# A change to a kernel

A Trainium2 kernel in raw Bass. Each change is traced through the code before it is run; then its result is given, and at the end why.

## The inputs

From the reference program:

~~~python
kernel_name = 'mk_gnn_preln_d2_gnn_r32_714f70'
~~~

The reference program's inputs, by name, type and shape:

~~~text
x: float32 [3125, 128]
src: int32 [53125]
dst: int32 [53125]
L0_gnn_W_in: float32 [128, 128]
L0_gnn_b_in: float32 [128]
L0_gnn_W1: float32 [128, 256]
L0_gnn_b1: float32 [256]
L0_gnn_W2: float32 [256, 128]
L0_gnn_b2: float32 [128]
L0_gnn_clearance: float32 [1]
L1_gnn_W1: float32 [128, 128]
L1_gnn_b1: float32 [128]
L1_gnn_W2: float32 [128, 128]
L1_gnn_b2: float32 [128]
~~~

## The kernel

This version passes the check below. Parts that the changes do not touch are left out, as marked.

~~~python
from contextlib import ExitStack
import concourse.bass as bass
from concourse import mybir
F32 = mybir.dt.float32
F16 = mybir.dt.float16
I32 = mybir.dt.int32
BF16 = mybir.dt.bfloat16
ALU = mybir.AluOpType
ACT = mybir.ActivationFunctionType
AX = mybir.AxisListType
NODES = 3125
P = 128
FULL = NODES // P
LAST = NODES - FULL * P
TILES = FULL + 1
SHORT = TILES - 1
STACK = 64
EDGES = 53125
FEAT = 128
HID = 256
STEPS = 12
DT = 0.5
EPS = 1e-5
GROUP_TILES = 4
GROUPS = [(0, 4), (4, 4), (8, 4), (12, 4), (16, 4), (21, 4), (20, 1)]
NG = len(GROUPS)
TAIL = NG - 1
SPANS = [(k0 * P, min(nt * P, NODES - k0 * P)) for k0, nt in GROUPS]
K_ORDER = [(k, g) for g, (k0, nt) in enumerate(GROUPS[:TAIL]) for k in range(k0, k0 + nt) if k != SHORT]
K_ORDER += [(SHORT, TAIL - 1), (GROUPS[TAIL][0], TAIL)]
K_FIRST = [e for e in K_ORDER if e[0] != SHORT] + [e for e in K_ORDER if e[0] == SHORT]
FIRST_BANK = [7, 6, 0, 1, 2, 6, 7]
HEAD = 2 * GROUP_TILES
LAST_HEAD = GROUP_TILES
WIN = 5
WINDOWS = NODES // WIN
WQ = 125
WCOLS = WINDOWS // WQ
WROW = TILES * WIN
SLOTS = 128
CHUNK = EDGES // WQ
BANK_WIN = 4
BANKS = 3
BATCH = BANKS * BANK_WIN
BATCHES = WINDOWS // BATCH
RUN = 2
EVERY = 4
TURN_AT = [2 + EVERY * g for g in range(NG)]
PROD_AT = [b + EVERY // 2 for b in TURN_AT]
LO_AT = [b + 4 for b in PROD_AT]
ENTRY_BATCHES = (LO_AT[-1] + 2) // 2 * 2
EARLY_FROM = LO_AT[0] + 2
EARLY_TILES = 2
EARLY_PARTS = [(0, FULL), (0, min(EARLY_TILES * (BATCHES - ENTRY_BATCHES), FULL))]
assert EARLY_FROM + FULL <= ENTRY_BATCHES
PACK = 4096
LANES = 32
BLOCK = NODES // 5
HALVES = [(0, 313), (313, BLOCK - 313)]
SUB = 5
TURNS = CHUNK // SUB
OPEN = 1
SCRATCH = TILES * FEAT + 512 + 128 + 1024 + 256 + 512
SPLIT_TOP = 14
LN_SCALE = 2.0**11
ROW_BOUND = 12.0
def gnn_kernel(nc, x, src, dst, W_in, b_in, W1, b1, W2, b2, clearance, G1, gb1, G2, gb2, out):
    ctx = ExitStack()
    with ctx:
        def sb(name, shape, dt):
            return ctx.enter_context(nc.sbuf_tensor(name, shape, dt))
        def sem(name):
            return ctx.enter_context(nc.semaphore(name))
        rdeg_dram = nc.dram_tensor("rdeg_scratch", (NODES,), F32).ap()
        dinv_dram = nc.dram_tensor("dinv_scratch", (NODES,), F32).ap()
        deg_dram = nc.dram_tensor("deg_scratch", (NODES,), F32).ap()
        packed_dram = nc.dram_tensor("packed_scratch", (EDGES,), I32).ap()
        x2_dram = nc.dram_tensor("x2_scratch", (NODES, FEAT), F32).ap()
        rest_dram = nc.dram_tensor("rest_scratch", (TILES, P, NODES), F16).ap()
        adj_flat = sb("adj", [P, TILES * NODES + 1], F16)
        adj = adj_flat[:, 0:TILES * NODES].rearrange("p (k d) -> p k d", k=TILES)
# ... lines 82 to 96 left out
        def col(n):
            at[0] += n
            return cols[:, at[0] - n:at[0]]
# ... lines 100 to 103 left out
        deg_sum = col(1)
        ones_col = col(1)
        total = col(1)
# ... lines 107 to 119 left out
        root = col(TILES)
# ... lines 121 to 150 left out
        key_r = half[:, o + 626:o + 626 + WINDOWS]
# ... lines 152 to 182 left out
        o = [0]
        def place(n, like=room):
            o[0] += n
            return like[:, o[0] - n:o[0]]
        e_in_d = place(CHUNK + 1, roomi)
        e_in_s = place(CHUNK, roomi)
        chunk_d = place(CHUNK + 2)
        first = place(1)
        thresholds = place(WINDOWS)
        past = place(WINDOWS)
        here = place(WINDOWS)
        packed = place(CHUNK, roomi)
        found = place(WCOLS)
        start_f = place(WCOLS)
        start_i = place(WCOLS, roomi)
        wfirst = place(WCOLS)
        wbase = place(WCOLS)
        junk = place(WCOLS * CHUNK).rearrange("p (g c) -> p g c", g=WCOLS)
        n = WCOLS * SLOTS
        wedge_i = place(n, roomi).rearrange("p (g e) -> p g e", g=WCOLS)
        wedge = place(n).rearrange("p (g e) -> p g e", g=WCOLS)
        tall, talli = adj_flat[:, :].bitcast(F32), adj_flat[:, :].bitcast(I32)
        edge_i = place(WINDOWS, talli)
        lane_i = place(WINDOWS, talli)
        row_i = place(WINDOWS, talli)
        ones16 = place(1, tall).bitcast(F16)
        o[0] += o[0] % 2
        steps16 = place((WIN + 1) * (WINDOWS + 1) // 2, tall).bitcast(F16)[:, 0:(WIN + 1) * WINDOWS].rearrange(
            "p (d q) -> p d q", d=WIN + 1)
        assert o[0] <= TILES * NODES // 2
        ps = ctx.enter_context(nc.psum_tensor("ps", [128, 8, 512], F32))
        ps_agg = [ps[:, 0, :], ps[:, 1, :], ps[:, 2, :]]
        ps_hid = [ps[:, 3, :], ps[:, 4, :]]
        ps_hid_tail = [ps[:, 7, 0:P], ps[:, 7, P:2 * P]]
        ps_out = [ps[:, 5, :], ps[:, 6, :]]
        s_x = [sem(f"x_loaded{g}") for g in range(NG)]
        s_w = sem("weights_loaded")
        s_dst = sem("destinations_loaded")
        s_src = sem("sources_loaded")
        s_decay = sem("clearance_loaded")
        s_b_in = sem("entry_weights_loaded")
# ... lines 224 to 226 left out
        s_const = sem("search_constants_made")
        s_ident = sem("identity_made")
        s_counts = sem("one_hot_counts_made")
        s_here = sem("chunk_choices_ready")
        s_packed = sem("packed_edges_ready")
        s_packed_out = sem("packed_edges_stored")
        s_chunk = sem("chunk_rows_ready")
        s_start = sem("window_starts_ready")
        s_wedges = [sem(f"window_edges_loaded{g}") for g in range(WCOLS)]
        s_keys = sem("window_edges_based")
        s_keysT = sem("window_edges_transposed")
        s_edge = sem("slot_edges_ready")
        s_bits = sem("slot_fields_ready")
        s_steps = sem("destination_steps_ready")
        s_counted = sem("destination_steps_summed")
        s_ln = sem("norm_factors_ready")
        s_deg = sem("degrees_counted")
        s_degsum = sem("degrees_summed")
        s_flag = sem("flag_ready")
# ... lines 246 to 318 left out
        def rows(t, dram, g):
            k0, nt = GROUPS[g]
            k1 = min(k0 + nt, FULL)
            pairs = [(t[:, k0:k1, :], dram[k0 * P:k1 * P, :].rearrange("(k p) f -> p k f", p=P))]
            if k0 + nt == TILES:
                pairs.append((t[0:LAST, SHORT, :], dram[FULL * P:NODES, :]))
            return pairs
        def parts(g):
            return 2 if sum(GROUPS[g]) == TILES else 1
        def tiles_of(t, g):
            k0, nt = GROUPS[g]
            return t[:, k0:k0 + nt, :].rearrange("p k f -> p (k f)")
        def window_layout(a):
            return a.rearrange("(g q d) -> q g d", g=WCOLS, q=WQ)
        @block.sync
        def _(sp):
# ... lines 335 to 339 left out
            sp.wait_ge(s_pad, 1)
            sp.dma_start(e_in_d[0:112, 0:CHUNK], d_v[0:112, :]).then_inc(s_dst, 16)
            sp.dma_start(e_in_d[112:WQ, 0:CHUNK], d_v[112:WQ, :]).then_inc(s_dst, 16)
            with nc.allow_non_contiguous_dma("the first edge of the next row of each"):
                sp.dma_start(e_in_d[0:WQ - 1, CHUNK:CHUNK + 1], d_next[:, 0:1]).then_inc(s_dst, 16)
            sp.dma_start(e_in_s[0:112, :], s_v_[0:112, :]).then_inc(s_src, 16)
            sp.dma_start(e_in_s[112:WQ, :], s_v_[112:WQ, :]).then_inc(s_src, 16)
# ... lines 347 to 353 left out
            def store_norms(done):
                sp.dma_start(window_layout(rdeg_dram), rdeg[0:WQ, :].rearrange("p (g d) -> p g d", g=WCOLS)
                             ).then_inc(done, 16)
                sp.dma_start(window_layout(dinv_dram), dinv[0:WQ, :].rearrange("p (g d) -> p g d", g=WCOLS)
                             ).then_inc(done, 16)
            def load_norm_columns(done):
                with nc.allow_non_contiguous_dma("a column of one float per node"):
                    sp.dma_start(dinv_col[:, 0:FULL], dinv_dram[0:FULL * P].rearrange("(k p) -> p k", p=P)
                                 ).then_inc(done, 16)
                    sp.dma_start(dinv_col[0:LAST, SHORT:TILES],
                                 dinv_dram[FULL * P:NODES].rearrange("(k p) -> p k", p=LAST)).then_inc(done, 16)
# ... lines 365 to 368 left out
            sp.wait_ge(s_dcol, 32)
            sp.wait_ge(s_flag, 1)
            missed = sp.value_load(flag[0:1, 0:1], min_val=0, max_val=1)
            with sp.If(missed != 0):
                sp.wait_ge(s_last[2], 1)
                sp.dma_start(e_raw.bitcast(I32), dst.rearrange("(p c) -> p c", c=CHUNK)).then_inc(g_in, 16)
                sp.dma_start(e_sk.bitcast(I32), src.rearrange("(p c) -> p c", c=CHUNK)).then_inc(g_in, 16)
                with sp.Fori(0, 5) as j:
                    with sp.Fori(0, TILES) as k:
# ... lines 378 to 388 left out
                sp.wait_ge(g_pair, 16)
                sp.dma_start(adj[STACK:P, SHORT, :], adj[0:STACK, SHORT, :]).then_inc(g_apair, 16)
                sp.wait_ge(g_norms, 1)
                store_norms(g_normso)
# ... lines 393 to 420 left out
        def _(pool):
# ... lines 422 to 425 left out
            nc.gpsimd.iota(chunk_d[:, CHUNK + 1:CHUNK + 2], pattern=[[0, 1]], base=0, channel_multiplier=CHUNK, **big)
            nc.gpsimd.iota(wfirst, pattern=[[WQ * WIN, WCOLS]], base=0, channel_multiplier=WIN, **big).then_inc(s_const, 1)
            nc.gpsimd.memset(ident[:, :], 0.0).then_inc(s_ident, 1)
            pool.wait_ge(s_ident, 1)
            nc.gpsimd.memset(ones16, 1.0)
            nc.gpsimd.memset(ones_col, 1.0)
            nc.gpsimd.affine_select(out=ident[:, :], in_=ident[:, :], compare_op=ALU.not_equal, fill=1.0,
                                    base=0, pattern=[[-1, P]], channel_multiplier=1).then_inc(s_ident, 1)
            nc.gpsimd.memset(lo[:, SHORT, :], 0.0)
            nc.gpsimd.memset(bias_ones, 1.0)
# ... lines 436 to 457 left out
            for g in range(WCOLS):
                pool.wait_ge(s_start, g + 1)
                nc.gpsimd.indirect_dma_start(
                    wedge_i[:, g, :], None, packed_dram.rearrange("(n o) -> n o", o=1),
                    bass.IndirectOffsetOnAxis(ap=start_i[:, g:g + 1], axis=0)).then_inc(s_wedges[g], 16)
            pool.wait_ge(s_ln, 1)
            for g, (k0, nt) in enumerate(GROUPS):
# ... lines 465 to 467 left out
                last.then_inc(s_y, 1)
            pool.wait_ge(s_flag, 1)
            missed = pool.value_load(flag[0:1, 0:1], min_val=0, max_val=1)
            with pool.If(missed != 0):
# ... lines 472 to 474 left out
                def stream_rest(turn, g):
                    c0, n = SPANS[g]
                    with pool.Fori(0, TILES) as k:
                        pool.wait_ge(s_restu, (turn * NG + g) * TILES + k + OPEN)
                        pool.dma_start(rest_tile[:, 0:n],
                                       rest_dram[bass.ds(k, 1), :, c0:c0 + n].rearrange("k p d -> p (k d)")
                                       ).then_inc(s_rest[g], 16)
                with pool.Fori(0, STEPS + 2) as t:
                    for g in range(NG):
                        stream_rest(t, g)
        @block.tensor
        def _(pe):
            for done in (*s_mm, g_done, s_restu, s_hid, s_out):
                pe.sem_inc(done, OPEN)
            pe.wait_ge(s_here, 1)
            for g in range(WCOLS):
                nc.tensor.matmul(ps[0:WQ, g, 0:CHUNK + 2], here[:, g * WQ:(g + 1) * WQ], chunk_d, start=True, stop=True
                                 ).then_inc(s_chunk, 1)
            pe.wait_ge(s_ident, 2)
            for g in range(WCOLS):
                pe.wait_ge(s_keys, g + 1)
                nc.tensor.transpose(ps[:, g, 0:WQ], wedge[:, g, :], ident[0:WQ, 0:WQ]).then_inc(s_keysT, 1)
            pe.wait_ge(s_steps, 1)
            for g in range(WCOLS):
                for d in range(WIN + 1):
                    mm = nc.tensor.matmul(ps[0:WQ, 6, g * (WIN + 1) + d:g * (WIN + 1) + d + 1],
                                          steps16[:, d, g * WQ:(g + 1) * WQ], ones16[:, 0:1], start=True, stop=True)
            mm.then_inc(s_counted, 1)
            def degree_total():
                pe.wait_ge(s_deg, 1)
                nc.tensor.matmul(ps[0:1, 6, 64:65], deg_sum[0:WQ, :], ones_col[0:WQ, :], start=True, stop=True
                                 ).then_inc(s_degsum, 1)
            def entry_transpose(g):
                k0, nt = GROUPS[g]
                pe.wait_ge(s_y, g + 1)
                if g == 0:
                    pe.wait_ge(s_flag, 1)
                else:
                    pe.wait_ge(s_upd, g)
                for i in range(nt):
                    mm = nc.tensor.transpose(ps[:, 6, i * P:(i + 1) * P], state[:, k0 + i, :], ident[:, :])
                mm.then_inc(s_yT, 1)
            def entry_product(g, part):
                k0, nt = GROUPS[g]
                if part == 1:
                    for i in range(nt // 2, nt):
                        mm = nc.tensor.matmul(ps[:, 6, i * FEAT:(i + 1) * FEAT], yT[g % 2][:, i, :], w_in[:, :],
                                              start=False, stop=(i == nt - 1))
                    mm.then_inc(s_e, 1)
                    return
                pe.wait_ge(s_b_in, 64)
                pe.wait_ge(s_terms, 1)
                pe.wait_ge(s_yTc, g + 1)
                nc.tensor.matmul(ps[:, 6, 0:nt * FEAT], bias_ones,
                                 bias_terms.rearrange("p (o f) -> p o f", o=1).broadcast_to((terms, nt, FEAT)),
                                 start=True, stop=False)
                for i in range(nt // 2):
                    nc.tensor.matmul(ps[:, 6, i * FEAT:(i + 1) * FEAT], yT[g % 2][:, i, :], w_in[:, :],
                                     start=False, stop=False)
            def window(buf, w, bank, place):
                b, i_ = w // RUN, w % RUN
                target = bank[:, 0:BANK_WIN * WROW].rearrange("p (k c) -> p k c", k=TILES)
                return nc.tensor.matmul(target[:, :, place * WIN:(place + 1) * WIN], Lb[buf][:, b, :, i_],
                                        Rb[buf][:, b, :, i_].rearrange("p (k d) -> p k d", d=WIN),
                                        start=True, stop=True)
            def multiply(u, i):
                pe.wait_ge(s_lr[u], i + 1)
                pe.wait_ge(s_ev[u], i + OPEN)
                for w in range(BATCH):
                    mm = window(u, w, ps[:, 3 * u + w // BANK_WIN, :], w % BANK_WIN)
                mm.then_inc(s_mm[u], 1)
            def first_sums(g, part):
                c0, n = SPANS[g]
                for at in range(*part):
                    k = K_FIRST[at][0]
                    for values in (hi, lo):
                        if values is hi or k != SHORT:
                            mm = nc.tensor.matmul(ps[:, FIRST_BANK[g], 0:n], values[:, k, :], adj[:, k, c0:c0 + n],
                                                  start=(at == 0 and values is hi), stop=(k == SHORT))
                return mm
            for b in range(ENTRY_BATCHES):
                multiply(b % 2, b // 2)
                if b == 1:
                    degree_total()
                if b in TURN_AT:
                    entry_transpose(TURN_AT.index(b))
                if b in PROD_AT:
                    entry_product(PROD_AT.index(b), 0)
                if b - 1 in PROD_AT:
                    entry_product(PROD_AT.index(b - 1), 1)
                if EARLY_FROM <= b < EARLY_FROM + FULL:
                    place = b - EARLY_FROM
                    pe.wait_ge(s_lo, K_FIRST[place][1] + 1)
                    first_sums(0, (place, place + 1))
            pe.wait_ge(s_lo, NG)
            for b in range(ENTRY_BATCHES, BATCHES):
                multiply(b % 2, b // 2)
                for place in range((b - ENTRY_BATCHES) * EARLY_TILES, (b - ENTRY_BATCHES + 1) * EARLY_TILES):
                    if place < FULL:
                        first_sums(1, (place, place + 1))
            pe.wait_ge(s_last[0], 1)
            pe.wait_ge(s_ev[0], BATCHES // 2 + OPEN)
            window(0, 0, ps[:, 0, :], 0).then_inc(s_last[1], 1)
            missed = pe.value_load(flag[0:1, 0:1], min_val=0, max_val=1)
            with pe.If(missed != 0):
                pe.wait_ge(s_last[2], 1)
                for g in range(2):
                    if EARLY_PARTS[g][1]:
                        c0, n = SPANS[g]
                        nc.tensor.matmul(ps[:, FIRST_BANK[g], 0:n], hi[:, 0, :], adj[:, 0, c0:c0 + n],
                                         start=False, stop=True)
                pe.wait_ge(g_conv, 1)
                def tile_sum(j, number, left):
                    first = (j * (TILES + 1) + number) * TURNS
                    pe.wait_ge(g_ready, first + 1)
                    for b, (c0, n) in enumerate(HALVES):
                        nc.tensor.matmul(ps[:, b, 0:n], g_zero, c625[:, c0:c0 + n], start=True, stop=False)
                    with pe.Fori(0, TURNS) as c:
                        pe.wait_ge(g_ready, first + c + 1)
                        for s in range(SUB):
                            for b, (c0, n) in enumerate(HALVES):
                                mm = nc.tensor.matmul(ps[:, b, 0:n], left(s), gR[:, s, c0:c0 + n],
                                                      start=False, stop=False)
                        mm.then_inc(g_done, 1)
                    for b, (c0, n) in enumerate(HALVES):
                        mm = nc.tensor.matmul(ps[:, b, 0:n], g_zero, c625[:, c0:c0 + n], start=False, stop=True)
                    mm.then_inc(g_tile, 1)
                with pe.Fori(0, 5) as j:
                    with pe.Fori(0, TILES) as k:
# ... lines 604 to 613 left out
            def add_rest(turn, g, bank, r):
                n = SPANS[g][1]
                pe.wait_ge(s_rest[g], (turn * TILES + r + 1) * 16)
                nc.tensor.matmul(bank, hi[:, bass.ds(r, 1), :].rearrange("p k f -> p (k f)"), rest_tile[:, 0:n],
                                 start=False, stop=False)
                nc.tensor.matmul(bank, lo[:, bass.ds(r, 1), :].rearrange("p k f -> p (k f)"), rest_tile[:, 0:n],
                                 start=False, stop=False).then_inc(s_restu, 1)
# ... lines 621 to 624 left out
                def product(values, k, is_first, is_last):
                    return nc.tensor.matmul(bank, values[:, k, :], adj[:, k, c0:c0 + n], start=is_first, stop=is_last)
# ... lines 627 to 651 left out
            def hidden(t, g):
                n = SPANS[g][1]
                pe.wait_ge(s_aggT, t * NG + g + 1 + OPEN)
                pe.wait_ge(s_gelu, t * 2 * NG + (2 * g if g < TAIL else 0) + OPEN)
                for h in range(2):
                    nc.tensor.matmul(ps_hid_tail[h] if g == TAIL else ps_hid[h][:, 0:n], w1[:, h * FEAT:(h + 1) * FEAT],
                                     agg[g == TAIL][:, 0:n], start=True, stop=True).then_inc(s_hid, 1)
            def outputs(t, g):
                nt = GROUPS[g][1]
                pe.wait_ge(s_gelu, t * 2 * NG + 2 * g + 2 + OPEN)
                pe.wait_ge(s_tanh, t * NG + (g if g < TAIL else 0) + OPEN)
                for i in range(nt):
                    for h in range(2):
                        mm = nc.tensor.matmul(ps_out[g == TAIL][:, i * FEAT:(i + 1) * FEAT],
                                              hid[g == TAIL][:, h, i * P:(i + 1) * P], w2[:, h, :],
                                              start=(h == 0), stop=(h == 1))
                mm.then_inc(s_out, 1)
            def step(t, last):
                for g in range(NG):
# ... lines 671 to 689 left out
                def rest_and_short(g):
                    c0, n = SPANS[g]
                    bank = ps[:, FIRST_BANK[g], 0:n]
                    with pe.If(missed != 0):
                        with pe.Fori(0, TILES) as r:
                            add_rest(0, g, bank, r)
                    first_sums(g, (FULL, TILES)).then_inc(s_agg, 1)
# ... lines 697 to 723 left out
            for layer in range(2):
                def product(g):
                    nt = GROUPS[g][1]
                    pe.wait_ge(c_aggT[layer], g + 1)
                    if 0 < g < TAIL:
                        pe.wait_ge(c_use[layer], g)
                    for i in range(nt):
                        mm = nc.tensor.matmul(ps_out[g == TAIL][:, i * FEAT:(i + 1) * FEAT],
                                              agg[g == TAIL][:, i * P:(i + 1) * P], wg[:, layer, :],
                                              start=True, stop=True)
                    mm.then_inc(c_out[layer], 1)
                if layer == 0:
                    pe.wait_ge(s_diag, 2)
                    for part in ((0, LAST_HEAD, 12), (1, 0, 12), (0, 12, 20), (1, 12, 20)):
                        edge_sums(STEPS, part[0], (c_hi[0], c_lo[0]), 0, part[1:])
                for g in range(NG):
# ... lines 740 to 743 left out
                    edge_sums(STEPS + layer, g, (c_hi[layer], c_lo[layer]), 0,
                              (20 if layer == 0 and g < 2 else 0, TILES)).then_inc(c_agg[layer], 1)
                    if g >= 1:
                        product(g - 1)
                    if layer == 0 and g == 3:
                        pe.wait_ge(s_sq, 1)
                        nc.tensor.matmul(ps[:, 7, 0:1], ones_all, top[:, 0:1], start=True, stop=True).then_inc(s_sqT, 1)
                product(TAIL)
        @block.scalar
        def _(act):
            def split_hi(group, state_count, factor):
                act.wait_ge(s_upd, state_count)
                nc.scalar.activation(tiles_of(hi, group), tiles_of(state, group), ACT.Copy, scale=factor
                                     ).then_inc(s_hi, 1)
            for done in (*s_ev, s_gelu, s_tanh):
                act.sem_inc(done, OPEN)
            with nc.allow_non_contiguous_dma("one float on every partition"):
                act.dma_start(decay, clearance.rearrange("(a f) -> a f", a=1).broadcast_to((128, 1))).then_inc(s_decay, 16)
            act.dma_start(w_in[:, :], W_in).then_inc(s_b_in, 16)
# ... lines 763 to 771 left out
                act.dma_start(bias[:, i + 1, :], b.rearrange("(a f) -> a f", a=1).broadcast_to((P, FEAT))
                              ).then_inc(s_w, 16)
            with nc.allow_non_contiguous_dma("a bias of 256 as two columns"):
                act.dma_start(b1c[:, :], b1.rearrange("(h p) -> p h", p=FEAT)).then_inc(s_w, 16)
            def slot_edges(g):
                act.wait_ge(s_keysT, g + 1)
                nc.scalar.activation(edge_i[:, g * WQ:(g + 1) * WQ], ps[:, g, 0:WQ], ACT.Relu).then_inc(s_edge, 1)
            def slot_keys(g):
                act.wait_ge(s_bits, g + 1)
                q = slice(g * WQ, (g + 1) * WQ)
                nc.scalar.activation(key_l[:, q], row_i[:, q], ACT.Copy)
                nc.scalar.activation(key_r[:, q], lane_i[:, q], ACT.Copy).then_inc(s_kc, 1)
            slot_edges(0)
            for g in range(1, WCOLS):
                slot_edges(g)
                slot_keys(g - 1)
            slot_keys(WCOLS - 1)
            act.wait_ge(s_var, 1)
            nc.scalar.activation(ln_a[:, :], ln_b[:, :], ACT.Sqrt).then_inc(s_std, 1)
            def entry_copy(g):
                nt = GROUPS[g][1]
                act.wait_ge(s_yT, g + 1)
                if g >= 2:
                    act.wait_ge(s_e, g - 1)
                nc.scalar.activation(yT[g % 2][:, 0:nt, :], ps[:, 6, 0:nt * P].rearrange("p (k f) -> p k f", f=P),
                                     ACT.Relu).then_inc(s_yTc, 1)
            def entry_tanh(g):
                act.wait_ge(s_e, g + 1)
                nc.scalar.activation(tiles_of(state, g), ps[:, 6, 0:GROUPS[g][1] * FEAT], ACT.Tanh).then_inc(s_upd, 1)
            def evict(u, i):
                act.wait_ge(s_mm[u], i + 1 + OPEN)
                nc.scalar.activation(
                    adj[:, :, bass.ds((i * 2 + u) * BATCH * WIN, BATCH * WIN)].rearrange(
                        "p k (b c) -> p b k c", b=BANKS),
                    ps[:, 3 * u:3 * u + 3, 0:BANK_WIN * WROW].rearrange(
                        "p b (k c) -> p b k c", k=TILES), ACT.Copy).then_inc(s_ev[u], 1)
            for b in range(ENTRY_BATCHES):
                evict(b % 2, b // 2)
                if b == 2:
                    act.wait_ge(s_deg1, 1)
                    nc.scalar.activation(root[0:WQ, :], root[0:WQ, :], ACT.Sqrt).then_inc(s_sqrt, 1)
                if b in TURN_AT:
                    entry_copy(TURN_AT.index(b))
                if b - 1 in PROD_AT:
                    entry_tanh(PROD_AT.index(b - 1))
                    split_hi(PROD_AT.index(b - 1), PROD_AT.index(b - 1) + 1, first_scale)
            with act.Fori(ENTRY_BATCHES // 2, BATCHES // 2) as i:
                for u in range(2):
                    evict(u, i)
            act.wait_ge(s_last[1], 1)
            nc.scalar.activation(
                adj[:, :, NODES - WIN:NODES],
                ps[:, 0, 0:BANK_WIN * WROW].rearrange("p (k c) -> p k c", k=TILES)[:, :, 0:WIN],
                ACT.Copy).then_inc(s_last[2], 1)
            act.wait_ge(s_last[2], 1)
            act.dma_start(adj[STACK:P, SHORT, :], adj[0:STACK, SHORT, :]).then_inc(s_pair, 16)
            def gelu(t, g):
                n = SPANS[g][1]
                act.wait_ge(s_out, t * NG + (g if g < TAIL else 0) + OPEN)
                for h in range(2):
                    act.wait_ge(s_hid, t * 2 * NG + 2 * g + (2 if g == TAIL else h + 1) + OPEN)
                    nc.scalar.activation(hid[g == TAIL][:, h, 0:n],
                                         ps_hid_tail[h] if g == TAIL else ps_hid[h][:, 0:n], ACT.Gelu,
                                         bias=b1c[:, h:h + 1], scale=now_unscale
                                         ).then_inc(s_gelu, 1)
            def tanh(t, g):
                n = GROUPS[g][1] * FEAT
                act.wait_ge(s_bias, t * NG + g + 1)
                act.wait_ge(s_upd, (t + 1) * NG + g)
                nc.scalar.activation(act_out[:, 0:n], ps_out[g == TAIL][:, 0:n], ACT.Tanh
                                     ).then_inc(s_tanh, 1)
            def next_hi(t, g):
                split_hi(g, (t + 1) * NG + g + 1, next_scale[:, :])
            def step(t, last):
                def norm_hi(g):
                    act.wait_ge(s_t, g + 1)
                    nc.scalar.activation(tiles_of(hi, g), tiles_of(state, g), ACT.Relu).then_inc(c_hi[0], 1)
# ... lines 849 to 897 left out
            with act.Fori(1, STEPS - 1) as t:
                step(t, False)
            step(STEPS - 1, True)
            act.wait_ge(s_top, 1)
            act.wait_ge(c_agg[0], NG)
# ... lines 903 to 907 left out
        def _(dve):
            chain = [0]
            def link(ins):
                chain[0] += 1
                ins.then_inc(s_v, 1)
                dve.wait_ge(s_v, chain[0])
            V = nc.vector
            for done in (g_kept, g_degk, s_aggT):
                dve.sem_inc(done, OPEN)
            dve.wait_ge(s_const, 1)
            link(V.tensor_scalar(wbase, wfirst, float(PACK), -float(P), ALU.mult, ALU.add))
            dve.wait_ge(s_dst, 48)
            link(V.tensor_copy(first, e_in_d[:, 0:1]))
            V.memset(first[0:1, :], -1.0)
            link(V.tensor_copy(chunk_d[:, 0:CHUNK + 1], e_in_d))
            dve.wait_ge(s_src, 32)
            V.scalar_tensor_tensor(out=packed, in0=e_in_d[:, 0:CHUNK], scalar=float(PACK), in1=e_in_s, op0=ALU.mult,
                                   op1=ALU.add).then_inc(s_packed, 1)
            link(V.tensor_scalar(past, thresholds, chunk_d[:, CHUNK:CHUNK + 1], None, ALU.is_gt))
            V.scalar_tensor_tensor(out=here, in0=thresholds, scalar=first, in1=past, op0=ALU.is_gt, op1=ALU.subtract
                                   ).then_inc(s_here, 1)
            for g in range(WCOLS):
                dve.wait_ge(s_chunk, g + 1)
                link(V.tensor_scalar(junk[:, g, :], ps[0:WQ, g, 0:CHUNK], wfirst[:, g:g + 1], 0.0, ALU.is_lt, ALU.add,
                                     accum_out=found[:, g:g + 1]))
                link(V.tensor_scalar(start_f[:, g:g + 1], found[:, g:g + 1], ps[0:WQ, g, CHUNK + 1:CHUNK + 2], 0.0,
                                     ALU.add, ALU.max))
                V.tensor_scalar(start_i[:, g:g + 1], start_f[:, g:g + 1], float(EDGES - SLOTS), None, ALU.min
                                ).then_inc(s_start, 1)
            dve.wait_ge(s_decay, 16)
            link(V.tensor_scalar(keep, decay, 0.0, -DT, ALU.max, ALU.mult))
            link(V.tensor_scalar(keep, keep, 1.0, None, ALU.add))
            V.tensor_scalar(now_keep, keep, 1 / DT, None, ALU.mult)
            link(V.scalar_tensor_tensor(out=decay, in0=keep, scalar=-1.0, in1=keep, op0=ALU.mult, op1=ALU.max))
            V.memset(bound[:, 0:1], 2.0)
            link(V.memset(pow2, 1.0 / (2 * DT)))
            link(V.tensor_tensor_scan(bound[:, 1:STEPS + 1], decay.broadcast_to((128, STEPS)), pow2[:, 1:STEPS + 1], 2.0,
                                      ALU.mult, ALU.add))
            def power_of_two(dst_, inverse, src_):
                link(V.tensor_scalar(dst_.bitcast(I32), src_.bitcast(I32), 0x7F800000, None, ALU.bitwise_and))
                link(V.tensor_scalar(inverse.bitcast(I32), dst_.bitcast(I32), -1.0, float(254 << 23),
                                     ALU.mult, ALU.add))
            power_of_two(pow2, scale, bound)
            link(V.tensor_scalar(scale, scale, 2.0**SPLIT_TOP, None, ALU.mult))
            V.tensor_scalar(first_scale, scale[:, 0:1], 1 / DT, None, ALU.mult)
            V.tensor_scalar(unscale, pow2, 2.0**-SPLIT_TOP * DT, None, ALU.mult).then_inc(s_tab, 1)
            mv = mean_var[:, :].rearrange("p (k s) -> p k s", s=2)
            def row_statistics(g):
                k0, nt = GROUPS[g]
                for k in range(k0, k0 + nt):
                    last_ = V.bn_stats(stats[:, k, :], state[:, k, :])
                return last_
            def variances():
                for k in range(TILES):
                    last_ = V.bn_aggr(mv[:, k, :], stats[:, k, :])
                link(last_)
                return V.tensor_scalar(ln_b[:, :], mv[:, :, 1], EPS, None, ALU.add)
            def key_group(g):
                dve.wait_ge(s_wedges[g], 16)
                V.tensor_scalar(wedge[:, g, :], wedge_i[:, g, :], wbase[:, g:g + 1], float(LANES * 1023), ALU.subtract,
                                ALU.min).then_inc(s_keys, 1)
            def key_fields(g):
                dve.wait_ge(s_edge, g + 1)
                q = slice(g * WQ, (g + 1) * WQ)
                V.tensor_scalar(row_i[:, q], edge_i[:, q], P - 1, None, ALU.bitwise_and)
                V.tensor_scalar(lane_i[:, q], edge_i[:, q], 7, None, ALU.arith_shift_right).then_inc(s_bits, 1)
            for g in range(NG):
                dve.wait_ge(s_x[g], 16 * parts(g))
                last = row_statistics(g)
                if g >= 2:
                    key_fields(g - 2)
                if 1 <= g <= WCOLS:
                    key_group(g - 1)
            link(last)
            variances().then_inc(s_var, 1)
            def degree_steps():
                dve.wait_ge(s_kc, WCOLS)
                for d in range(WIN + 1):
                    last_ = V.tensor_scalar(steps16[:, d, :], key_r, float(LANES * d + 1), None, ALU.is_ge)
                last_.then_inc(s_steps, 1)
            def degrees():
                dve.wait_ge(s_counted, 1)
                sums = ps[0:WQ, 6, 0:WCOLS * (WIN + 1)].rearrange("p (g d) -> p g d", d=WIN + 1)
                link(V.tensor_copy(root[0:WQ, :].rearrange("p (g d) -> p g d", d=WIN), sums[:, :, 1:WIN + 1]))
                link(V.tensor_tensor(deg[0:WQ, :].rearrange("p (g d) -> p g d", d=WIN), sums[:, :, 0:WIN],
                                     root[0:WQ, :].rearrange("p (g d) -> p g d", d=WIN), ALU.subtract))
                V.tensor_reduce(deg_sum[0:WQ, :], deg[0:WQ, :], AX.X, ALU.add).then_inc(s_deg, 1)
                V.tensor_scalar(root[0:WQ, :], deg[0:WQ, :], 1.0, None, ALU.add).then_inc(s_deg1, 1)
                link(V.tensor_scalar(rdeg[0:WQ, :], deg[0:WQ, :], 1.0, None, ALU.max))
                link(V.reciprocal(rdeg[0:WQ, :], rdeg[0:WQ, :]))
            def norm_factors():
                dve.wait_ge(s_std, 1)
                link(V.reciprocal(ln_a[:, :], ln_a[:, :]))
                V.scalar_tensor_tensor(out=ln_b[:, :], in0=mv[:, :, 0], scalar=-1.0, in1=ln_a[:, :], op0=ALU.mult,
                                       op1=ALU.mult).then_inc(s_ln, 1)
            def lo_of(group, values, factor):
                k0, nt = GROUPS[group]
                k1 = min(k0 + nt, FULL)
                op = ALU.max if factor is None else ALU.mult
                if k1 < k0 + nt:
                    V.scalar_tensor_tensor(out=hi[STACK:P, SHORT, :], in0=values[0:STACK, SHORT, :],
                                           scalar=0.0 if factor is None else factor[0:STACK, :],
                                           in1=hi[0:STACK, SHORT, :], op0=op, op1=ALU.subtract)
                return V.scalar_tensor_tensor(out=lo[:, k0:k1, :], in0=values[:, k0:k1, :],
                                              scalar=0.0 if factor is None else factor,
                                              in1=hi[:, k0:k1, :], op0=op, op1=ALU.subtract)
            def split_lo(group, hi_count, factor):
                dve.wait_ge(s_hi, hi_count)
                lo_of(group, state, factor).then_inc(s_lo, 1)
            def bias_of(row_, nt):
                return bias[:, row_:row_ + 1, :].broadcast_to((P, nt, FEAT))
            def one_hots(u, first_window, nw):
                b, w = max(nw // RUN, 1), min(nw, RUN)
                for buf, keys, counts in ((Lb[u], key_l, count_l), (Rb[u], key_r, count_r)):
                    m = buf.shape[2]
                    k_ = keys[:, bass.ds(first_window, nw)].rearrange("p (b o w) -> p b o w", o=1, w=w)
                    c_ = counts[:, :, 0:w].rearrange("p (o i) w -> p o i w", o=1)
                    last_ = V.tensor_tensor(buf[:, 0:b, :, 0:w], c_.broadcast_to((128, b, m, w)),
                                            k_.broadcast_to((128, b, m, w)), ALU.is_equal)
                return last_
            def batch(u, i):
                dve.wait_ge(s_mm[u], i + OPEN)
                one_hots(u, (i * 2 + u) * BATCH, BATCH).then_inc(s_lr[u], 1)
            dve.wait_ge(s_counts, 1)
            for b in range(ENTRY_BATCHES):
                dve.wait_ge(s_kc, min(b * BATCH + BATCH - 1, WINDOWS - 1) // WQ + 1)
                batch(b % 2, b // 2)
                if b == 0:
                    norm_factors()
                    degree_steps()
                if b == 1:
                    degrees()
                if b == 3:
                    dve.wait_ge(s_sqrt, 1)
                    V.reciprocal(dinv[0:WQ, :], root[0:WQ, :]).then_inc(s_norms, 1)
                if b == 2:
                    dve.wait_ge(s_degsum, 1)
                    link(V.tensor_copy(total[0:1, :], ps[0:1, 6, 64:65]))
                    V.tensor_scalar(flag[0:1, 0:1], total[0:1, :], float(EDGES), None, ALU.not_equal).then_inc(s_flag, 1)
                if b in LO_AT:
                    split_lo(LO_AT.index(b), LO_AT.index(b) + 1, first_scale)
            with dve.Fori(ENTRY_BATCHES // 2, BATCHES // 2) as i:
                for u in range(2):
                    batch(u, i)
            dve.wait_ge(s_mm[0], BATCHES // 2 + OPEN)
            one_hots(0, WINDOWS - 1, 1).then_inc(s_last[0], 1)
            missed = dve.value_load(flag[0:1, 0:1], min_val=0, max_val=1)
            with dve.If(missed != 0):
                dve.wait_ge(s_last[2], 1)
                dve.wait_ge(s_pair, 16)
# ... lines 1058 to 1065 left out
                def turns(j, number, with_left):
                    first_turn = (j * (TILES + 1) + number) * TURNS
                    with dve.Fori(0, TURNS) as c:
                        dve.wait_ge(g_conv, j * per_block + number + 2)
                        dve.wait_ge(g_done, first_turn + c + OPEN)
                        for s in range(SUB):
                            at_ = bass.ds(c * SUB + s, 1)
                            if with_left:
                                V.tensor_scalar(gL[:, s, :], c625[:, 0:128], e_sk[:, at_], None, ALU.is_equal)
                            last_ = V.tensor_scalar(gR[:, s, :], c625, e_dst[:, at_], None, ALU.is_equal)
                        last_.then_inc(g_ready, 1)
                    dve.wait_ge(g_tile, j * (TILES + 1) + number + 1)
                per_block = TILES + 2
                with dve.Fori(0, 5) as j:
                    V.tensor_copy(e_sk, e_src).then_inc(g_conv, 1)
                    with dve.Fori(0, TILES) as k:
# ... lines 1082 to 1091 left out
                        last.then_inc(g_kept, 1)
                        V.tensor_scalar(e_sk, e_sk, -float(P), None, ALU.add).then_inc(g_conv, 1)
                    turns(j, TILES, False)
                    dve.wait_ge(g_degs, (j + OPEN) * 16)
                    for b, (c0, n_) in enumerate(HALVES):
                        last = V.tensor_copy(g_deg[:, c0:c0 + n_], ps[0:1, b, 0:n_])
                    last.then_inc(g_degk, 1)
                    V.tensor_scalar(e_dst, e_dst, -float(BLOCK), None, ALU.add).then_inc(g_conv, 1)
                dve.wait_ge(g_degl, 16)
                number = [0]
                def then(ins):
                    number[0] += 1
                    ins.then_inc(g_chain, 1)
                    dve.wait_ge(g_chain, number[0])
# ... lines 1106 to 1123 left out
            def means(t, g, first=False):
                c0, n_ = SPANS[g]
                dve.wait_ge(s_agg, t * NG + g + 1)
                dve.wait_ge(s_hid, t * 2 * NG + (2 * g if g < TAIL else 0) + OPEN)
                source = ps[:, FIRST_BANK[g], :] if first else ps_agg[2 if g == TAIL else g % 2]
                V.tensor_tensor(agg[g == TAIL][:, 0:n_], source[:, 0:n_],
                                row[:, c0:c0 + n_], ALU.mult).then_inc(s_aggT, 1)
            def add_bias(t, g):
                nt = GROUPS[g][1]
                dve.wait_ge(s_out, t * NG + g + 1 + OPEN)
                p_ = ps_out[g == TAIL][:, 0:nt * FEAT].rearrange("p (k f) -> p k f", f=FEAT)
                V.tensor_tensor(p_, p_, bias_of(1, nt), ALU.add).then_inc(s_bias, 1)
            def update(t, g):
                n_ = GROUPS[g][1] * FEAT
                dve.wait_ge(s_tanh, t * NG + g + 1 + OPEN)
                V.scalar_tensor_tensor(out=tiles_of(state, g), in0=tiles_of(state, g), scalar=now_keep,
                                       in1=act_out[:, 0:n_], op0=ALU.mult, op1=ALU.add).then_inc(s_upd, 1)
            def next_lo(t, g):
                split_lo(g, (t + 1) * NG + g + 1, next_scale[:, :])
            def step_scales(t):
                dve.wait_ge(s_hi, (t + 1) * NG)
                dve.wait_ge(s_lo, (t + 1) * NG)
                V.tensor_scalar(now_unscale, unscale[:, bass.ds(t, 1)], 1.0, None, ALU.mult)
                V.tensor_scalar(next_scale, scale[:, bass.ds(t + 1, 1)], 1.0, None, ALU.mult).then_inc(s_now, 1)
# ... lines 1148 to 1174 left out
            def add_loops(g):
                k0, nt = GROUPS[g]
                k1 = min(k0 + nt, FULL)
                diag = adj_flat[:, k0 * span:k1 * span].rearrange("p (k r) -> p k r", r=span)[:, :, 0:P]
                last_ = V.tensor_tensor(diag, diag, ident[:, :].rearrange("p (o d) -> p o d", o=1).broadcast_to((P, k1 - k0, P)),
                                        ALU.add)
                if k1 < k0 + nt:
                    for p0 in (0, STACK):
                        corner = adj_flat[p0:p0 + LAST, FULL * span:FULL * span + LAST]
                        last_ = V.tensor_tensor(corner, corner, ident[p0:p0 + LAST, p0:p0 + LAST], ALU.add)
                last_.then_inc(s_diag, 1)
            def add_input(g):
                k0, nt = GROUPS[g]
# ... lines 1188 to 1199 left out
                for i in range(nt):
                    last_ = V.bn_aggr(mv[:, k0 + i, :], stats2[:, g % 3 * 4 + i, :])
                last_.then_inc(s_x2a, 1)
                dve.wait_ge(s_x2a, g + 1)
            def row_factors(k0, k1):
# ... lines 1205 to 1217 left out
            def norm_rows(g):
                k0, nt = GROUPS[g]
                dve.wait_ge(s_fac, 1 if g < 3 else 2 if g < 5 else 3)
                dve.wait_ge(s_x2o[g], 16 * parts(g))
                for k in range(k0, k0 + nt):
                    last_ = V.tensor_scalar(state[:, k, :], state[:, k, :], ln_a[:, k:k + 1], ln_b[:, k:k + 1],
                                            ALU.mult, ALU.add)
                last_.then_inc(s_t, 1)
            def norm_lo(g):
                dve.wait_ge(s_t, g + 1)
                dve.wait_ge(c_hi[0], g + 1)
                lo_of(g, state, None).then_inc(c_lo[0], 1)
# ... lines 1230 to 1299 left out
            for layer in range(2):
                def scaled(g):
                    c0, n_ = SPANS[g]
                    dve.wait_ge(c_agg[layer], g + 1)
                    if layer == 0:
                        dve.wait_ge(s_dinv[g], 16)
                    if 0 < g < TAIL:
                        dve.wait_ge(c_out[layer], g)
                    V.tensor_tensor(agg[g == TAIL][:, 0:n_], ps_agg[2 if g == TAIL else g % 2][:, 0:n_],
                                    row[:, c0:c0 + n_], ALU.mult).then_inc(c_aggT[layer], 1)
                def rows_out(g):
# ... lines 1311 to 1318 left out
                    if layer == 0:
# ... lines 1320 to 1322 left out
                        V.scalar_tensor_tensor(out=state[:, k0:k0 + nt, :], in0=a_, scalar=0.0, in1=d_,
                                               op0=ALU.max, op1=ALU.mult).then_inc(s_z, 1)
                        dve.wait_ge(s_z, g + 1)
                    else:
# ... lines 1327 to 1331 left out
                def next_layer_lo(g):
                    dve.wait_ge(c_hi[1], g + 1)
                    lo_of(g, state, top[:, 2:3]).then_inc(c_lo[1], 1)
# ... lines 1335 to 1367 left out
_INS = ["x", "src", "dst", "L0_gnn_W_in", "L0_gnn_b_in", "L0_gnn_W1", "L0_gnn_b1", "L0_gnn_W2", "L0_gnn_b2",
        "L0_gnn_clearance", "L1_gnn_W1", "L1_gnn_b1", "L1_gnn_W2", "L1_gnn_b2"]
_OUTS = [((NODES, FEAT), "float32")]
def kernel(**inputs):
# ... lines 1372 to 1377 left out
    for name in _INS:
        a = _np.ascontiguousarray(inputs[name])
        arrays[f"in_{name}_dram"] = a
        args.append(nc.dram_tensor(f"in_{name}_dram", a.shape, _mybir.dt.from_np(a.dtype), kind="ExternalInput").ap())
    for i, (shape, dtype) in enumerate(_OUTS):
        dt = _mybir.dt.from_np(_np.dtype(dtype))
        args.append(nc.dram_tensor(f"out_{i}_dram", shape, dt, kind="ExternalOutput").ap())
# ... lines 1385 to 1389 left out
~~~

## The check

Each version is built for the chip and then run in the instruction-level simulator with its race detector on. The run must end, and the outputs must be finite and agree with the reference within bounds. A version can fail by a data race, a semaphore race, a deadlock, NaN or inf, wrong values, a read of memory that it has not written, or a refusal by the build. The simulator fills memory that was never written with NaN and refuses most reads of bytes that still belong to an earlier tile.

## Change 1, to the kernel above

~~~diff
--- before.py
+++ after.py
@@ -207,8 +207,7 @@
         row_i = place(WINDOWS, talli)
         ones16 = place(1, tall).bitcast(F16)
         o[0] += o[0] % 2
-        steps16 = place((WIN + 1) * (WINDOWS + 1) // 2, tall).bitcast(F16)[:, 0:(WIN + 1) * WINDOWS].rearrange(
-            "p (d q) -> p d q", d=WIN + 1)
+        steps16 = [adj[:, 20 + 2 * (d // 3), WINDOWS * (2 + d % 3):WINDOWS * (3 + d % 3)] for d in range(WIN + 1)]
         assert o[0] <= TILES * NODES // 2
         ps = ctx.enter_context(nc.psum_tensor("ps", [128, 8, 512], F32))
         ps_agg = [ps[:, 0, :], ps[:, 1, :], ps[:, 2, :]]
@@ -494,22 +493,21 @@
             for g in range(WCOLS):
                 pe.wait_ge(s_keys, g + 1)
                 nc.tensor.transpose(ps[:, g, 0:WQ], wedge[:, g, :], ident[0:WQ, 0:WQ]).then_inc(s_keysT, 1)
-            pe.wait_ge(s_steps, 1)
-            for g in range(WCOLS):
-                for d in range(WIN + 1):
-                    mm = nc.tensor.matmul(ps[0:WQ, 6, g * (WIN + 1) + d:g * (WIN + 1) + d + 1],
-                                          steps16[:, d, g * WQ:(g + 1) * WQ], ones16[:, 0:1], start=True, stop=True)
-            mm.then_inc(s_counted, 1)
+            def degree_counts():
+                pe.wait_ge(s_steps, 1)
+                for g in range(WCOLS):
+                    for d in range(WIN + 1):
+                        mm = nc.tensor.matmul(ps[0:WQ, 7, g * (WIN + 1) + d:g * (WIN + 1) + d + 1],
+                                              steps16[d][:, g * WQ:(g + 1) * WQ], ones16[:, 0:1], start=True, stop=True)
+                mm.then_inc(s_counted, 1)
             def degree_total():
                 pe.wait_ge(s_deg, 1)
-                nc.tensor.matmul(ps[0:1, 6, 64:65], deg_sum[0:WQ, :], ones_col[0:WQ, :], start=True, stop=True
+                nc.tensor.matmul(ps[0:1, 7, 64:65], deg_sum[0:WQ, :], ones_col[0:WQ, :], start=True, stop=True
                                  ).then_inc(s_degsum, 1)
             def entry_transpose(g):
                 k0, nt = GROUPS[g]
                 pe.wait_ge(s_y, g + 1)
-                if g == 0:
-                    pe.wait_ge(s_flag, 1)
-                else:
+                if g >= 1:
                     pe.wait_ge(s_upd, g)
                 for i in range(nt):
                     mm = nc.tensor.transpose(ps[:, 6, i * P:(i + 1) * P], state[:, k0 + i, :], ident[:, :])
@@ -555,6 +553,8 @@
             for b in range(ENTRY_BATCHES):
                 multiply(b % 2, b // 2)
                 if b == 1:
+                    degree_counts()
+                if b == 4:
                     degree_total()
                 if b in TURN_AT:
                     entry_transpose(TURN_AT.index(b))
@@ -564,6 +564,8 @@
                     entry_product(PROD_AT.index(b - 1), 1)
                 if EARLY_FROM <= b < EARLY_FROM + FULL:
                     place = b - EARLY_FROM
+                    if place == 0:
+                        pe.wait_ge(s_flag, 1)
                     pe.wait_ge(s_lo, K_FIRST[place][1] + 1)
                     first_sums(0, (place, place + 1))
             pe.wait_ge(s_lo, NG)
@@ -781,6 +783,8 @@
                 q = slice(g * WQ, (g + 1) * WQ)
                 nc.scalar.activation(key_l[:, q], row_i[:, q], ACT.Copy)
                 nc.scalar.activation(key_r[:, q], lane_i[:, q], ACT.Copy).then_inc(s_kc, 1)
+            act.wait_ge(s_ident, 2)
+            nc.scalar.activation(root[:, 0:1], ones_col, ACT.Sqrt)
             slot_edges(0)
             for g in range(1, WCOLS):
                 slot_edges(g)
@@ -807,7 +811,7 @@
                         "p b (k c) -> p b k c", k=TILES), ACT.Copy).then_inc(s_ev[u], 1)
             for b in range(ENTRY_BATCHES):
                 evict(b % 2, b // 2)
-                if b == 2:
+                if b == 4:
                     act.wait_ge(s_deg1, 1)
                     nc.scalar.activation(root[0:WQ, :], root[0:WQ, :], ACT.Sqrt).then_inc(s_sqrt, 1)
                 if b in TURN_AT:
@@ -926,14 +930,6 @@
             link(V.tensor_scalar(past, thresholds, chunk_d[:, CHUNK:CHUNK + 1], None, ALU.is_gt))
             V.scalar_tensor_tensor(out=here, in0=thresholds, scalar=first, in1=past, op0=ALU.is_gt, op1=ALU.subtract
                                    ).then_inc(s_here, 1)
-            for g in range(WCOLS):
-                dve.wait_ge(s_chunk, g + 1)
-                link(V.tensor_scalar(junk[:, g, :], ps[0:WQ, g, 0:CHUNK], wfirst[:, g:g + 1], 0.0, ALU.is_lt, ALU.add,
-                                     accum_out=found[:, g:g + 1]))
-                link(V.tensor_scalar(start_f[:, g:g + 1], found[:, g:g + 1], ps[0:WQ, g, CHUNK + 1:CHUNK + 2], 0.0,
-                                     ALU.add, ALU.max))
-                V.tensor_scalar(start_i[:, g:g + 1], start_f[:, g:g + 1], float(EDGES - SLOTS), None, ALU.min
-                                ).then_inc(s_start, 1)
             dve.wait_ge(s_decay, 16)
             link(V.tensor_scalar(keep, decay, 0.0, -DT, ALU.max, ALU.mult))
             link(V.tensor_scalar(keep, keep, 1.0, None, ALU.add))
@@ -951,6 +947,14 @@
             link(V.tensor_scalar(scale, scale, 2.0**SPLIT_TOP, None, ALU.mult))
             V.tensor_scalar(first_scale, scale[:, 0:1], 1 / DT, None, ALU.mult)
             V.tensor_scalar(unscale, pow2, 2.0**-SPLIT_TOP * DT, None, ALU.mult).then_inc(s_tab, 1)
+            for g in range(WCOLS):
+                dve.wait_ge(s_chunk, g + 1)
+                link(V.tensor_scalar(junk[:, g, :], ps[0:WQ, g, 0:CHUNK], wfirst[:, g:g + 1], 0.0, ALU.is_lt, ALU.add,
+                                     accum_out=found[:, g:g + 1]))
+                link(V.tensor_scalar(start_f[:, g:g + 1], found[:, g:g + 1], ps[0:WQ, g, CHUNK + 1:CHUNK + 2], 0.0,
+                                     ALU.add, ALU.max))
+                V.tensor_scalar(start_i[:, g:g + 1], start_f[:, g:g + 1], float(EDGES - SLOTS), None, ALU.min
+                                ).then_inc(s_start, 1)
             mv = mean_var[:, :].rearrange("p (k s) -> p k s", s=2)
             def row_statistics(g):
                 k0, nt = GROUPS[g]
@@ -983,11 +987,11 @@
             def degree_steps():
                 dve.wait_ge(s_kc, WCOLS)
                 for d in range(WIN + 1):
-                    last_ = V.tensor_scalar(steps16[:, d, :], key_r, float(LANES * d + 1), None, ALU.is_ge)
+                    last_ = V.tensor_scalar(steps16[d], key_r, float(LANES * d + 1), None, ALU.is_ge)
                 last_.then_inc(s_steps, 1)
             def degrees():
                 dve.wait_ge(s_counted, 1)
-                sums = ps[0:WQ, 6, 0:WCOLS * (WIN + 1)].rearrange("p (g d) -> p g d", d=WIN + 1)
+                sums = ps[0:WQ, 7, 0:WCOLS * (WIN + 1)].rearrange("p (g d) -> p g d", d=WIN + 1)
                 link(V.tensor_copy(root[0:WQ, :].rearrange("p (g d) -> p g d", d=WIN), sums[:, :, 1:WIN + 1]))
                 link(V.tensor_tensor(deg[0:WQ, :].rearrange("p (g d) -> p g d", d=WIN), sums[:, :, 0:WIN],
                                      root[0:WQ, :].rearrange("p (g d) -> p g d", d=WIN), ALU.subtract))
@@ -1034,15 +1038,15 @@
                 batch(b % 2, b // 2)
                 if b == 0:
                     norm_factors()
+                if b == 1:
                     degree_steps()
-                if b == 1:
+                if b == 3:
                     degrees()
-                if b == 3:
+                if b == 6:
                     dve.wait_ge(s_sqrt, 1)
                     V.reciprocal(dinv[0:WQ, :], root[0:WQ, :]).then_inc(s_norms, 1)
-                if b == 2:
                     dve.wait_ge(s_degsum, 1)
-                    link(V.tensor_copy(total[0:1, :], ps[0:1, 6, 64:65]))
+                    link(V.tensor_copy(total[0:1, :], ps[0:1, 7, 64:65]))
                     V.tensor_scalar(flag[0:1, 0:1], total[0:1, :], float(EDGES), None, ALU.not_equal).then_inc(s_flag, 1)
                 if b in LO_AT:
                     split_lo(LO_AT.index(b), LO_AT.index(b) + 1, first_scale)
~~~

### Trace

1. Hunks in order.
- `steps16` becomes six slices of `adj`: k=20 and 22, columns 1250 to 3125.
- PE: the count matmuls become `degree_counts()`, reading `steps16[d]` and writing bank 7. `degree_total` also writes bank 7. `entry_transpose(0)` loses its `s_flag` wait.
- PE loop: counts at b==1, total at b==4, and an `s_flag` wait before the first early sum.
- ACT: a new wait `s_ident` 2 and a Sqrt of `ones_col` into `root[:, 0:1]`; the root Sqrt moves from b==2 to b==4.
- DVE: the window-start search moves below the decay tables; `degree_steps` goes to b==1, `degrees` to b==3, and `dinv`, `total` and `flag` to b==6. PSUM reads use bank 7.

2. Shapes of `steps16`. WINDOWS=625. For d=0..2, k=20 and columns are 1250:1875, 1875:2500, 2500:3125; for d=3..5 the same columns at k=22. The last ends at 3125=NODES, so all are in bounds. Each is [128,625] F16, and the lhsT slice is [128,125] against `ones16` [128,1], giving [125,1]. Some starts are odd element counts (62500+1875=64375). The Trainium skill's SBUF page asks only for a multiple of the element size, 2 bytes here. Legal.

3. Do these bytes overlap the scratch in `adj`? The `place` offsets in words: 426+425+427+1=1279; +1875=3154; +425=3579; +25=3604; +2125=5729; +1280=7009; +1875=8884; `ones16` is word 8884. The new slices start at F16 element 63750, word 31875. No placed scratch reaches them. The aliases in the left-out allocation lines are not visible, and nothing is guessed about them.

4. Does an eviction destroy `steps16` or `ones16` before `degree_counts` reads them? Evictions now start while the counts are pending, since `multiply(0)` and `multiply(1)` precede them. Batch b writes columns 60b to 60b+60 of every k. Batches 0 and 1 write 0 to 120. `ones16` is F16 element 17768, which is k=5, column 2143, written by batch 35. `steps16` starts at column 1250, first touched by batch 20 (1200 to 1260). Eviction 20 waits for `s_mm[0]` of batch 20, issued on PE after `degree_counts`, and the tensor-engine page says matmuls complete in program order. Later trips, up to batch 51 and the last window, come after that. Disjoint until then, ordered afterwards.

5. The counts used to stand before `multiply(0)`, so PE implicitly waited for `s_kc` 5 through `s_steps`. Does `multiply(0)` now overwrite banks 0 to 2 while ACT still reads the wedge transposes? Batch 0 needs only `s_kc` 1. But DVE runs `key_fields(0..4)` for g=2..6 before it, and each does `dve.wait_ge(s_edge, g + 1)`, reaching 5. All five `slot_edges` reads of banks 0 to 4 are therefore complete before `s_lr[0]` rises. Closed by that wait.

6. The same question for scratch under eviction 0 (columns 0 to 60 of every k). `row_i` and `lane_i` are read by `slot_keys`; the part under eviction 0 is in `lane_i` of group 1, and `slot_keys(1)` stands on ACT before `slot_edges(4)`, whose `s_edge` DVE awaits before `s_lr`, hence before `s_mm` and the eviction. `edge_i` is read by `key_fields`, before `s_lr`, hence before `s_mm` and the eviction. `wedge` is read by PE before `multiply(0)`. `key_r` lies in `half`, which every later batch reads while `adj` fills. No reader of the placed scratch remains except `ones16`, settled above.

7. Bank 7. Counts use columns 0 to 29, total column 64. Each matmul is a one-shot `start=True`, so clearing bits across the bank loses no data. Does PE write the total while DVE reads the counts? `degrees` links both PSUM reads before `tensor_reduce(...).then_inc(s_deg, 1)`, and PE waits `s_deg` 1. Does the early sum in bank 7 (`FIRST_BANK[0]`) meet the read of the total? EARLY_FROM = LO_AT[0]+2 = 10; at place 0 PE waits `s_flag` 1, raised after the linked copy of `total`. That sum starts with `start=True`. Ordered.

8. Bank 6 without the removed wait. `entry_transpose(0)` at b=2 is now its first printed user; the old wait protected a DVE read that has moved to bank 7. `s_y` 1 still guards `state`. Later groups still wait for `s_upd`. PE's later `value_load(flag)` follows the new wait at b=10. DVE's own load of `flag` follows `s_mm` waits for batches past 10, so it is ordered through PE.

9. Deadlock walk.
- DVE b=0: batch, norm factors (needs `s_std`). b=1: batch, then `degree_steps` with `s_kc` 5, which ACT gives before any eviction; `s_steps` rises.
- PE b=0, 1: multiplies with `s_ev` already at OPEN, then counts; `s_counted` rises.
- DVE b=2 and 3 need `s_mm` 2, met by multiplies 0 and 1; `degrees` gets `s_counted`, raising `s_deg` and `s_deg1`.
- PE b=2: transpose 0; ACT b=2: eviction and copy. PE b=4: multiply, total with `s_deg` from DVE b=3, then the first product half.
- ACT b=4: evict(0,2) needs `s_mm[0]` 4, then `s_deg1`; `s_sqrt` rises.
- DVE b=6: `batch(0, 3)` needs `s_mm[0]` 4, from PE b=4; `s_sqrt` and `s_degsum` both come from b=4. `s_flag` rises.
- PE b=10 finds `s_flag`. LO_AT starts at 8 and needs `s_hi` 1 from ACT b=5.
No cycle. The last entry batch is 33; places run 0 to 23 over b=10 to 33, unchanged.

10. The ACT Sqrt. Who writes `ones_col`? Pool's memset, ahead of the `affine_select` that lifts `s_ident` to 2. Each Q7 core takes instructions in turn and completion needs all eight, so `s_ident` 2 covers that memset. Pool's printed path to it waits only on its own first increment. The write to `root[:, 0:1]` and DVE's later copy into `root`: `slot_keys` raises `s_kc` afterwards on ACT's strict FIFO, and DVE waits `s_kc` 5 before `degrees`. The full `root[0:WQ]` is then overwritten, so the dummy 1.0 cannot survive into `dinv`. Partitions 125 to 127 are not read by the printed lines.

11. DVE's moved search. Its inputs are banks 0 to 4 and `wfirst`; the next writers of those banks are the wedge transposes, behind `s_keys`, still later on DVE. `s_decay` comes from ACT's opening DMA, with no dependence on the search. `link` counts in program order, so its values stay consistent, and `start_i` is still made before the `s_wedges` waits.

12. The root chain: `deg` is linked, then root = deg+1 raises `s_deg1`, ACT takes the Sqrt, and DVE inverts after `s_sqrt`. `rdeg` is linked before `s_norms`. SP's `s_norms` consumer is partly left out; the delay from b=3 to b=6 depends on no product there. Values are unchanged.

13. Nothing found fails. The riskiest new access is `steps16` inside `adj` while evictions run; the eviction column range with `act.wait_ge(s_mm[u], i + 1 + OPEN)` closes it. The bank 7 reuse is closed by the new `s_flag` wait. The remaining doubt is aliases in left-out allocations. The forecast is a pass.

Verdict before the run: it passes the check (chance of passing: 88 in 100).

### Result

The version passed the check. It also gave the right result on a Trainium2 chip.

## Why change 1 passed

A near version failed with a data race:

~~~text
RaceCondition: Single-core race (core 0)
WRITE(adj) without proper synchronization with prior op WRITE(adj) which is DVE instruction #108, but this WRITE is only synchronized with DVE instructions through #102.
Prior Instruction I-5476 : DVE TensorScalarPtr out=[dt.float16@adj_set+18397:[[78126, 128], [1, 625]]] in=[dt.float16@scratch_set+7204:[[11264, 128], [1, 625]], 33] op0=AluOpType.is_ge reverse0=False op1=AluOpType.bypass reverse1=False apply_transpose=False is_tensor_scalar_addr=False is_scalar_tensor_tensor=False is_tensor_tensor_scan=False negate_second_output=False 
[cut]
~~~

From that version to this one:

~~~diff
--- before.py
+++ after.py
@@ -208,6 +208,5 @@
         ones16 = place(1, tall).bitcast(F16)
         o[0] += o[0] % 2
-        steps16 = place((WIN + 1) * (WINDOWS + 1) // 2, tall).bitcast(F16)[:, 0:(WIN + 1) * WINDOWS].rearrange(
-            "p (d q) -> p d q", d=WIN + 1)
+        steps16 = [adj[:, 20 + 2 * (d // 3), WINDOWS * (2 + d % 3):WINDOWS * (3 + d % 3)] for d in range(WIN + 1)]
         assert o[0] <= TILES * NODES // 2
         ps = ctx.enter_context(nc.psum_tensor("ps", [128, 8, 512], F32))
@@ -500,5 +499,5 @@
                     for d in range(WIN + 1):
                         mm = nc.tensor.matmul(ps[0:WQ, 7, g * (WIN + 1) + d:g * (WIN + 1) + d + 1],
-                                              steps16[:, d, g * WQ:(g + 1) * WQ], ones16[:, 0:1], start=True, stop=True)
+                                              steps16[d][:, g * WQ:(g + 1) * WQ], ones16[:, 0:1], start=True, stop=True)
                 mm.then_inc(s_counted, 1)
             def degree_total():
@@ -989,5 +988,5 @@
                 dve.wait_ge(s_kc, WCOLS)
                 for d in range(WIN + 1):
-                    last_ = V.tensor_scalar(steps16[:, d, :], key_r, float(LANES * d + 1), None, ALU.is_ge)
+                    last_ = V.tensor_scalar(steps16[d], key_r, float(LANES * d + 1), None, ALU.is_ge)
                 last_.then_inc(s_steps, 1)
             def degrees():
~~~

Evictions are where this could break most easily. PE now issues `multiply(0)` and `multiply(1)` before `degree_counts()`, so ACT may evict batches 0 and 1 while DVE writes `steps16` and PE reads it. Batch b fills columns 60b to 60b+60 of every k in `adj`, so these two fill columns 0 to 120.

The line that keeps it right is the new `steps16`: k=20 and 22, columns 1250 to 3125. Batch 20 is the first to touch them, and its matmuls follow the counts on PE, where matmuls complete in program order (a skill page).

The near version kept the old placement at F16 element 17772. Slice d=1 starts at 18397, as the message prints, and ends at 19022. Row k=6 starts at 18750, so that slice covers its columns 0 to 272, of which batches 0 and 1 overwrite 0 to 120. The other WRITE is cut, but counting DVE's printed instructions gives #102 for the second one-hot of `batch(0, 0)`, #106 for that of `batch(1, 0)` and #108 for slice d=1, so it is `evict(0, 0)`; `evict(1, 0)` would be synchronized through #106. `evict(0, 0)` waits only for matmuls fed by the one-hots of `batch(0, 0)`, which DVE issued before `degree_steps`, matching "only synchronized with DVE instructions through #102".

In the kernel before the change the counts preceded `multiply(0)`, so every eviction came after them. The deciding rule comes from the code and the message: nothing orders an early eviction with `degree_steps`, so their columns must be disjoint.

The trace in hindsight. Step 4 decided it: it set the columns of the early evictions against `steps16` and `ones16`, then used PE order for batch 20 and later. Its numbers recount correctly, including `ones16` at element 17768, k=5, column 2143, batch 35. Steps 3, 10 and 12 touch left-out lines: the aliases of the scratch, Pool's opening lines and SP's use of `s_norms`. The pass settles those doubts for the simulated run, and the chip gave the right result too. The trace did not name the old placement's wrap into k=6, columns 0 to 272, which the near version exposes. The near version on a chip: not run.

To carry over. When work on scratch inside a large buffer moves later than the first writes that fill that buffer, convert each scratch slice to the buffer's own rows and columns, including a slice that wraps into the next row, and compare it with what every fill not ordered after the work writes.
